# A change to a kernel

A Trainium2 kernel in raw Bass. Each change is traced through the code before it is run; then its result is given, and at the end why.

## The inputs

From the reference program:

~~~python
kernel_name = 'mk_lm_tower_d1_tok_ids1024_r4_9ceb83'
~~~

The reference program's inputs, by name, type and shape:

~~~text
x: int32 [8, 512]
L0_tok_W: float32 [50257, 256]
L0_tok_lora_A: float32 [8, 50257]
L0_tok_lora_B: float32 [256, 8]
L0_attn_W_Q: float32 [16, 256, 1]
L0_attn_W_K: float32 [16, 256, 1]
L0_attn_W_V: float32 [16, 256, 64]
L0_attn_W_O: float32 [256, 64, 16]
L0_ffn_W: float32 [256, 256]
L0_ffn_b: float32 [256]
L0_ffn_lora_down: float32 [4, 100]
L0_ffn_lora_up: float32 [50, 4]
L0_ffn_down_aux: float32 [100, 256]
L0_ffn_up_aux: float32 [256, 50]
~~~

## The kernel

This version passes the check below. Parts that the changes do not touch are left out, as marked.

~~~python
from contextlib import ExitStack
import concourse.bass as bass
from concourse import mybir
F32 = mybir.dt.float32
F32R = mybir.dt.float32r
I32 = mybir.dt.int32
ALU = mybir.AluOpType
ACT = mybir.ActivationFunctionType
P = 128
BATCHES = 8
C = 4
T = C * P
D = 256
KD = D // P
H = 16
E = 64
HE = H * E
PAIRS = HE // P
G = 4
HG = H // G
FEAT = 2
R = 8
COPIES = 4
QKV = HE + 2 * H
THIRD = QKV // 3
VLAST = HE - 2 * THIRD
# ... lines 27 to 33 left out
C_LO_K, C_LO_Q, C_HEAD, C_HALFPI = 3 * P, 3 * P + 1, 3 * P + 2, 3 * P + 2 + HG
C_EPS, C_POWER = C_HALFPI + 1, C_HALFPI + 2
N_CONST = C_POWER + 1
class Batch:
    def __init__(self, fixed, reg=None):
        self.fixed, self.reg = fixed, reg
        self.parity = fixed % 2
    def __add__(self, n):
        return Batch(self.fixed + n, self.reg)
    def times(self, n, k=0):
        v = self.fixed * n + k
        return v if self.reg is None else self.reg * (2 * n) + v
def done(b, per, k):
    return b.times(per, k)
# ... lines 48 to 50 left out
def tower(nc, idx, table, wqkv, wo, wff, ld_t, lu_t, da, ua_t, lb_t, bias, consts, out):
    with ExitStack() as ctx:
# ... lines 53 to 56 left out
        cst = sb("cst", [P, N_CONST])
# ... lines 58 to 62 left out
        wqkv_hi, wqkv_lo = (sb(f"wqkv_{n}", [P, KD, QKV], F32R) for n in ("hi", "lo"))
# ... lines 64 to 70 left out
        h1 = sb("h1", [P, 2, C, D])
        h2 = sb("h2", [P, C, D])
        y1, y2 = sb("y1", [P, C, D]), sb("y2", [P, C, D])
        y1_hi, y1_lo = (sb(f"y1_{n}", [P, KD, T], F32R) for n in ("hi", "lo"))
        y2_hi, y2_lo = (sb(f"y2_{n}", [P, KD, T], F32R) for n in ("hi", "lo"))
        ln = [sb(f"ln{i}", [P, C, 6]) for i in (1, 2)]
        ln_mv = [sb(f"ln_mv{i}", [P, C, 2]) for i in (1, 2)]
        ln_ve = [sb(f"ln_ve{i}", [P, C]) for i in (1, 2)]
        ln_rstd = [sb(f"ln_rstd{i}", [P, C]) for i in (1, 2)]
        V = sb("V", [P, C, HE])
        th = sb("th", [P, C, 2 * H])
# ... lines 82 to 91 left out
        wts = sb("wts", [P, 2, H, P])
        st_mask = sb("st_mask", [P, HG, E])
        st_hi = sb("st_hi", [P, HG * E], F32R)
        st = sb("st", [P, HG * E], F32R)
        at_hi, at_lo = (sb(f"at_{n}", [P, PAIRS, C, P], F32R) for n in ("hi", "lo"))
        outb = sb("outb", [P, 2, C, D])
        raw_qkv = V[:, :, :].rearrange("p c n -> p (c n)")[:, 0:KD * QKV].rearrange("p (k n) -> p k n", k=KD)
        raw = wts[:, :, :, :].rearrange("p a h t -> p (a h t)")
        raw_wo = raw[:, 0:PAIRS * D].rearrange("p (k n) -> p k n", k=PAIRS)
        raw_ff = raw[:, PAIRS * D:(PAIRS + KD) * D].rearrange("p (k n) -> p k n", k=KD)
        small = h2[:, :, :]
        raw_da, raw_ua, raw_lb, low2 = (small[:, i, :] for i in range(4))
# ... lines 104 to 112 stand in the diff
        s_cst, s_idx, s_wqkv, s_wo, s_small = (sem(n) for n in ("cst_loaded", "idx_loaded", "wqkv_loaded", "wo_loaded", "small_loaded"))
        s_zero, s_low, s_whi, s_wdone, s_lb2, s_lbhi = (
            sem(n) for n in ("zeros_ready", "low_rank_mm", "w_hi_ready", "w_ready", "lb2_ready", "lb_hi_ready"))
        s_lowc, s_wff, s_lbs = sem("low_rank_copied"), sem("wff_whole"), sem("lb_stack_ready")
        s_idxc = sem("idx_copied")
        s_gather = [sem(f"gathered{i}") for i in range(2)]
        s_arep, s_atp, s_ahi, s_ast, s_lora, s_h1 = (
            sem(n) for n in ("a_rep_ready", "a_turned", "a_hi_ready", "a_stack_ready", "lora_mm", "h1_ready"))
        s_stats = [sem(f"ln{i}_stats") for i in (1, 2)]
        s_mv = [sem(f"ln{i}_mean_var") for i in (1, 2)]
        s_ve = [sem(f"ln{i}_var_eps") for i in (1, 2)]
        s_rstd = [sem(f"ln{i}_rstd") for i in (1, 2)]
        s_y = [sem(f"y{i}_ready") for i in (1, 2)]
        s_ytp = [sem(f"y{i}_turned") for i in (1, 2)]
        s_yhi = [sem(f"y{i}_hi_ready") for i in (1, 2)]
        s_ylo = [sem(f"y{i}_lo_ready") for i in (1, 2)]
        s_vmm, s_vev, s_fk, s_fq, s_cumk = (
            sem(n) for n in ("qkv_mm", "qkv_copied", "k_features", "q_features", "k_sums_mm"))
        s_krep, s_prod, s_den, s_rden, s_fqn, s_qrep = (
            sem(n) for n in ("k_rep_ready", "den_products", "den_ready", "rden_ready", "fqn_ready", "q_rep_ready"))
        s_ktp, s_khi, s_kmix, s_kgrp = (sem(n) for n in ("k_turned", "k_hi_ready", "k_mix_ready", "k_group_ready"))
        s_qtp, s_qhi, s_qmix, s_qhead, s_qgrp = (
            sem(n) for n in ("q_turned", "q_hi_ready", "q_mix_ready", "q_head_ready", "q_group_ready"))
        s_wmm, s_wts, s_at = sem("weights_mm"), sem("weights_masked"), sem("attention_mm")
        s_stmm, s_stm, s_sthi, s_st = (
            sem(n) for n in ("state_mm", "state_masked", "state_hi_ready", "state_ready"))
        s_athi, s_atlo = sem("at_hi_ready"), sem("at_lo_ready")
        s_omm, s_h2, s_h2b, s_ffmm, s_out = (
# ... lines 141 to 176 left out
        def _(pool):
            def gather(b, fresh=False):
                if not fresh:
                    pool.wait_ge(s_h1, done(b + -2, 2, 2))
                nc.gpsimd.tensor_copy(idx_cur[:, b.parity, :], idx_sb[:, bass.ds(b.times(C), C)]).then_inc(s_idxc, 1)
                pool.wait_ge(s_idxc, done(b, 1, 1))
                nc.gpsimd.tensor_tensor(idx_seen[:, :], idx_cur[:, b.parity, :], idx_cur[:, b.parity, :], ALU.add)
                for c in range(C):
                    pool.indirect_dma_start(
                        out=emb[:, b.parity, c, :], out_offset=None, in_=table,
                        in_offset=bass.IndirectOffsetOnAxis(ap=idx_cur[:, b.parity, c:c + 1], axis=0),
                    ).then_inc(s_gather[b.parity], 16)
            def add_bias(b):
                pool.wait_ge(s_h2, done(b, 2, 2))
                pool.wait_ge(s_stored[b.parity], done_parity(b, 16, 16))
# ... lines 192 to 223 stand in the diff
                return nc.tensor.matmul(*args, skip_group_check=True, **kw)
            def split_mm(dst, lhs, rhs, slabs):
                n = 0
                for k in range(slabs):
                    for x, w in ((0, 0), (1, 0), (0, 1)):
                        last = mm(dst, lhs(x, k), rhs(w, k), start=(n == 0), stop=(n == 3 * slabs - 1))
                        n += 1
                return last
            def low_rank():
                pe.wait_ge(s_small, 16 * SMALL_LOADS)
                mm(misc[0:4, 0:D], raw_ld[0:100, 0:4], raw_da[0:100, :], start=True, stop=True).then_inc(s_low, 1)
                pe.wait_ge(s_lowc, 1)
                mm(misc[0:50, 0:D], raw_lu[0:4, 0:50], low1[0:4, :], start=True, stop=True).then_inc(s_low, 1)
# ... lines 237 to 241 left out
            def turn(src):
                for c in range(C):
                    last = nc.tensor.transpose(misc[:, c * P:(c + 1) * P], src(c), ident)
                return last
            def turn_a(b):
# ... lines 247 to 256 stand in the diff
                last.then_inc(s_lora, 1)
            def turn_y(which, y, b, pair):
                pe.wait_ge(s_y[which], done(b, 2, pair + 1))
                for i in range(2):
                    for k in range(KD):
                        j = k * 2 + i
# ... lines 263 to 287 stand in the diff
                    last.then_inc(s_omm, 1)
            def k_sums(b):
                pe.wait_ge(s_fk, done(b, 1, 1))
                mm(misc[:, 0:C * H * FEAT], causal, fk[:, :, :].rearrange("p c n -> p (c n)"), start=True, stop=False)
                n = H * FEAT
                for c in range(C - 1):
                    later = C - 1 - c
                    last = mm(misc[:, (c + 1) * n:C * n].rearrange("p (c n) -> p c n", n=n), ones,
                              fk[:, c, :].unsqueeze(1).to_broadcast([P, later, n]), start=False, stop=(c == C - 2))
# ... lines 297 to 303 stand in the diff
                turn(lambda c: q_rep[:, c, :]).then_inc(s_qtp, 1)
            def weights(b, c, g):
                n = c * G + g
                if n == 0:
                    pe.wait_ge(s_kgrp, done(b, 1, 1))
                    pe.wait_ge(s_qhead, done(b, 1, 1))
                if n >= 2:
                    pe.wait_ge(s_wts, done(b, C * G, n - 1))
# ... lines 312 to 329 stand in the diff
                    pe.wait_ge(s_stm, done(b, C - 1, c))
                for g in range(G):
                    last = mm(state_ps[32 * g:32 * (g + 1), :], k_rep[:, c, 32 * g:32 * (g + 1)],
                              V[:, c, g * HG * E:(g + 1) * HG * E], start=(c == 0), stop=True,
                              tile_position=(0, 32 * g))
                last.then_inc(s_stmm, 1)
            def attend(b, c, g):
                pe.wait_ge(s_wts, done(b, C * G, c * G + g + 1))
# ... lines 338 to 408 stand in the diff
                    heads_free(b, c, first)
                    if c > 0:
# ... lines 411 to 449 stand in the diff
                    act.wait_ge(s_qrep, done(b + -1, 1, 1))
                for f, ready, o in ((fk, s_fk, H), (fq, s_fq, 0)):
                    pairs = f[:, :, :].rearrange("p c (h f) -> p c h f", f=FEAT)
                    nc.scalar.activation(pairs[:, :, :, 0], th[:, :, o:o + H], ACT.Sin, scale=QUARTER_PI,
                                         bias=cst[:, C_HALFPI:C_HALFPI + 1])
                    nc.scalar.activation(pairs[:, :, :, 1], th[:, :, o:o + H], ACT.Sin,
                                         scale=QUARTER_PI).then_inc(ready, 1)
            def hi_of_misc(turned, ready, mixed_before):
                act.wait_ge(*turned)
                if mixed_before is not None:
                    act.wait_ge(*mixed_before)
                copy(round_hi[:, :], misc).then_inc(ready, 1)
            def k_groups(b):
                act.wait_ge(s_kmix, done(b, 1, 1))
# ... lines 464 to 467 left out
            def q_groups(b):
                act.wait_ge(s_qmix, done(b, 1, 1))
# ... lines 470 to 473 left out
            def y_hi(which, hi, b, pair):
                act.wait_ge(s_ytp[which], done(b, 2, pair + 1))
                copy(hi[:, :, 2 * pair * P:2 * (pair + 1) * P], misc.rearrange("p (k t) -> p k t", k=KD))\
                    .then_inc(s_yhi[which], 1)
            def state_hi(b, c):
                act.wait_ge(s_stm, done(b, C - 1, c + 1))
# ... lines 480 to 486 stand in the diff
            copy(wqkv_hi[:, :, :], raw_qkv).then_inc(s_whi, 1)
            act.wait_ge(s_wo, 16)
            copy(wo_hi[:, :, :], raw_wo).then_inc(s_whi, 1)
            act.wait_ge(s_low, 1)
            copy(low1[0:4, :], misc[0:4, 0:D]).then_inc(s_lowc, 1)
            act.wait_ge(s_low, 2)
            copy(low2[0:50, :], misc[0:50, 0:D]).then_inc(s_lowc, 1)
            act.wait_ge(s_lb2, 1)
            copy(round_hi[:, 0:D], lb2).then_inc(s_lbhi, 1)
# ... lines 496 to 526 stand in the diff
            y_hi(1, y2_hi, e, 1)
        @block.vector
        def _(dve):
            tt = nc.vector.tensor_tensor
            def stack(dst, hi, whole, lo_rows):
                return nc.vector.scalar_tensor_tensor(dst, hi.bitcast(F32), lo_rows, whole, ALU.mult, ALU.add)
            def a_copies(b):
                dve.wait_ge(s_gather[b.parity], done_parity(b, 16 * C, 16 * C))
                if not (b.reg is None and b.fixed == 0):
                    dve.wait_ge(s_atp, done(b + -1, 1, 1))
                nc.vector.tensor_copy(
                    a_rep[:, :, 0:COPIES * R].rearrange("p c (n r) -> p c n r", r=R),
                    emb[:, b.parity, :, D:ROW].unsqueeze(2).to_broadcast([P, C, COPIES, R])).then_inc(s_arep, 1)
            def a_to_stack(b):
                dve.wait_ge(s_ahi, done(b, 1, 1))
                stack(a_stack[:, :], round_hi[:, :], misc, lo_k).then_inc(s_ast, 1)
            def add_lora(b, pair):
# ... lines 544 to 568 stand in the diff
                tt(lo[:, :, t], misc.rearrange("p (k t) -> p k t", k=KD), hi[:, :, t].bitcast(F32),
                   ALU.subtract).then_inc(s_ylo[which], 1)
            def k_copies(b):
                dve.wait_ge(s_fk, done(b, 1, 1))
                nc.vector.tensor_copy(
                    k_rep[:, :, :].rearrange("p c (g n x) -> p (c g) n x", g=G, n=COPIES),
                    fk[:, :, :].rearrange("p c (g x) -> p (c g) x", g=G).unsqueeze(2)
                    .to_broadcast([P, C * G, COPIES, HG * FEAT])).then_inc(s_krep, 1)
            def q_over_den(b):
# ... lines 578 to 580 left out
                tt(flat(prod), flat(fq), misc[:, 0:C * H * FEAT], ALU.mult).then_inc(s_prod, 1)
                dve.wait_ge(s_prod, done(b, 1, 1))
# ... lines 583 to 591 left out
                nc.vector.tensor_copy(
                    q_rep[:, :, :].rearrange("p c (g n x) -> p (c g) n x", g=G, n=COPIES),
                    fqn[:, :, :].rearrange("p c (g x) -> p (c g) x", g=G).unsqueeze(2)
                    .to_broadcast([P, C * G, COPIES, HG * FEAT])).then_inc(s_qrep, 1)
            def k_to_mix(b, first):
                dve.wait_ge(s_khi, done(b, 1, 1))
                if not first:
                    dve.wait_ge(s_kgrp, done(b + -1, 1, 1))
                stack(k_mix[:, :], round_hi[:, :], misc, lo_k).then_inc(s_kmix, 1)
            def q_to_mix(b, first):
                dve.wait_ge(s_qhi, done(b, 1, 1))
                if not first:
                    dve.wait_ge(s_qgrp, done(b + -1, 1, 1))
                stack(q_mix[:, :], round_hi[:, :], misc, lo_q).then_inc(s_qmix, 1)
            def q_heads(b):
                dve.wait_ge(s_qmix, done(b, 1, 1))
                for h in range(HG):
                    last = nc.vector.tensor_scalar(q_head[:, h, :], q_mix[:, :], cst[:, C_HEAD + h:C_HEAD + h + 1],
                                                   None, ALU.mult)
                last.then_inc(s_qhead, 1)
            def add_attention(b, pair):
                dve.wait_ge(s_omm, done(b, 2, pair + 1))
                if pair == 0 and not (b.reg is None and b.fixed == 0):
                    dve.wait_ge(s_h2b, done(b + -1, 1, 1))
                tt(h2[:, 2 * pair:2 * pair + 2, :], h1[:, b.parity, 2 * pair:2 * pair + 2, :], proj_ps[pair],
                   ALU.add).then_inc(s_h2, 1)
            def mask(b, c, g):
                n = c * G + g
                dve.wait_ge(s_wmm, done(b, C * G, n + 1))
                if c >= 2:
                    dve.wait_ge(s_at, done(b, C * G, n - 2 * G + 1))
                tt(wts[:, c % 2, g * HG:(g + 1) * HG, :], ps[:, 5 + n % 2, :].rearrange("p (h t) -> p h t", t=P),
                   causal.unsqueeze(1).to_broadcast([P, HG, P]), ALU.mult).then_inc(s_wts, 1)
            def mask_state(b, c):
                dve.wait_ge(s_stmm, done(b, C - 1, c + 1))
                tt(st_mask[:, :, :], state_ps.rearrange("p (h e) -> p h e", e=E),
                   cst[:, C_HEAD:C_HEAD + HG].unsqueeze(2).to_broadcast([P, HG, E]), ALU.mult).then_inc(s_stm, 1)
            def state_to_stack(b, c):
                dve.wait_ge(s_sthi, done(b, C - 1, c + 1))
# ... lines 631 to 637 stand in the diff
                if pair == 0:
                    dve.wait_ge(s_h2b, done(b, 1, 1))
                o = outb[:, b.parity, 2 * pair:2 * pair + 2, :]
                tt(o, o, misc_pair, ALU.add).then_inc(s_out, 1)
            nc.vector.memset(h2[:, :, :], 0.0).then_inc(s_zero, 1)
# ... lines 643 to 645 left out
            b0 = Batch(0)
# ... lines 647 to 650 left out
            tt(raw_ff, raw_ff, misc_pair, ALU.add).then_inc(s_wff, 1)
            dve.wait_ge(s_lbhi, 1)
            stack(lb_stack[:, :], round_hi[:, 0:D], lb2, lo_q).then_inc(s_lbs, 1)
            for n, (lo, whole, hi) in enumerate(((wqkv_lo, raw_qkv, wqkv_hi), (wo_lo, raw_wo, wo_hi),
                                                 (wff_lo, raw_ff, wff_hi))):
                dve.wait_ge(s_whi, n + 1)
                tt(lo[:, :, :], whole, hi[:, :, :].bitcast(F32), ALU.subtract).then_inc(s_wdone, 1)
            a_copies(b0)
# ... lines 659 to 729 stand in the diff
    row = np.arange(P)
    a[:, C_CAUSAL:C_CAUSAL + P] = row[:, None] <= row[None, :]
    a[:, C_ONES:C_ONES + P] = 1
    a[:, C_IDENT:C_IDENT + P] = np.eye(P)
    copy = row // (HG * FEAT) % COPIES
# ... lines 735 to 742 left out
def kernel(x, L0_tok_W, L0_tok_lora_A, L0_tok_lora_B, L0_attn_W_Q, L0_attn_W_K, L0_attn_W_V, L0_attn_W_O,
# ... lines 744 to 763 left out
    arrays, args = {}, []
    for name, a in layout.items():
        a = np.ascontiguousarray(a)
        arrays[f"in_{name}"] = a
        args.append(nc.dram_tensor(f"in_{name}", a.shape, mybir.dt.from_np(a.dtype), kind="ExternalInput").ap())
    args.append(nc.dram_tensor("out_h", (BATCHES * T, D), F32, kind="ExternalOutput").ap())
# ... lines 770 to 772 left out
~~~

## The check

Each version is built for the chip and then run in the instruction-level simulator with its race detector on. The run must end, and the outputs must be finite and agree with the reference within bounds. A version can fail by a data race, a semaphore race, a deadlock, NaN or inf, wrong values, a read of memory that it has not written, or a refusal by the build. The simulator fills memory that was never written with NaN and refuses most reads of bytes that still belong to an earlier tile.

## Change 1, to the kernel above

~~~diff
--- before.py
+++ after.py
@@ -104,9 +104,10 @@
         small_b = y2[:, :, :]
         raw_ld, raw_lu, low1, lb2 = (small_b[:, i, :] for i in range(4))
         ps = ctx.enter_context(nc.psum_tensor("ps", [P, 8, 512], F32))
-        heads_ps = [ps[:, 0:2, :].rearrange("p a (b t) -> p (a b) t", t=P),
-                    ps[:, 3:5, :].rearrange("p a (b t) -> p (a b) t", t=P)]
-        proj_ps = [ps[:, 3 + i, :].rearrange("p (c n) -> p c n", n=D) for i in range(2)]
+        heads_ps = ps[:, 0:2, :].rearrange("p a (b t) -> p (a b) t", t=P)
+        proj_ps = [ps[:, 4 - i, :].rearrange("p (c n) -> p c n", n=D) for i in range(2)]
+        def third_ps(c, j):
+            return ps[:, 3 + (1 + 3 * c + j) % 2, 0:THIRD]
         state_ps = ps[:, 2, 0:HG * E]
         misc = ps[:, 7, :]
         misc_pair = misc.rearrange("p (c n) -> p c n", n=D)
@@ -192,32 +193,40 @@
                 nc.gpsimd.tensor_tensor(outb[:, b.parity, :, :], h2[:, :, :],
                                         bias_sb[:, :].unsqueeze(1).to_broadcast([P, C, D]),
                                         ALU.add).then_inc(s_h2b, 1)
-            def norm_rstd(which, b):
-                pool.wait_ge(s_mv[which], done(b, 1, 1))
-                cols = [cst[:, i:i + 1].to_broadcast([P, C]) for i in (C_EPS, C_POWER)]
-                nc.gpsimd.tensor_tensor(ln_ve[which][:, :], ln_mv[which][:, :, 1], cols[0],
+            def norm_rstd(which, b, pair):
+                pool.wait_ge(s_mv[which], done(b, 2, pair + 1))
+                c = slice(2 * pair, 2 * pair + 2)
+                cols = [cst[:, i:i + 1].to_broadcast([P, 2]) for i in (C_EPS, C_POWER)]
+                nc.gpsimd.tensor_tensor(ln_ve[which][:, c], ln_mv[which][:, c, 1], cols[0],
                                         ALU.add).then_inc(s_ve[which], 1)
-                pool.wait_ge(s_ve[which], done(b, 1, 1))
-                nc.gpsimd.tensor_tensor(ln_rstd[which][:, :], ln_ve[which][:, :], cols[1],
+                pool.wait_ge(s_ve[which], done(b, 2, pair + 1))
+                nc.gpsimd.tensor_tensor(ln_rstd[which][:, c], ln_ve[which][:, c], cols[1],
                                         ALU.pow).then_inc(s_rstd[which], 1)
             pool.wait_ge(s_idx, 16)
             b0 = Batch(0)
             gather(b0, fresh=True)
             pool.wait_ge(s_small, 16 * SMALL_LOADS)
             pool.wait_ge(s_cst, 16)
-            norm_rstd(0, b0)
+            norm_rstd(0, b0, 0)
+            norm_rstd(0, b0, 1)
             def run(b, first, last):
+                prev, nxt = b + -1, b + 1
                 if not last:
-                    gather(b + 1, fresh=first)
-                if not first:
-                    add_bias(b + -1)
-                    norm_rstd(1, b + -1)
+                    gather(nxt, fresh=first)
+                if not first:
+                    add_bias(prev)
                 if not last:
-                    norm_rstd(0, b + 1)
+                    norm_rstd(0, nxt, 0)
+                if not first:
+                    norm_rstd(1, prev, 0)
+                    norm_rstd(1, prev, 1)
+                if not last:
+                    norm_rstd(0, nxt, 1)
             iterations(pool, run)
             e = Batch(BATCHES - 1)
             add_bias(e)
-            norm_rstd(1, e)
+            norm_rstd(1, e, 0)
+            norm_rstd(1, e, 1)
         @block.tensor
         def _(pe):
             def mm(*args, **kw):
@@ -247,10 +256,7 @@
                 pe.wait_ge(s_arep, done(b, 1, 1))
                 turn(lambda c: a_rep[:, c, :]).then_inc(s_atp, 1)
             def lora(b, pair):
-                if pair == 0:
-                    pe.wait_ge(s_ast, done(b, 1, 1))
-                else:
-                    pe.wait_ge(s_h1, done(b, 2, 1))
+                pe.wait_ge(s_ast, done(b, 1, 1))
                 for i in range(2):
                     t = (2 * pair + i) * P
                     last = mm(misc_pair[:, i, :], a_stack[:, t:t + P], lb_stack[:, :], start=(i == 0), stop=True)
@@ -263,25 +269,25 @@
                         last = nc.tensor.transpose(misc[:, j * P:(j + 1) * P], y[:, 2 * pair + i, k * P:(k + 1) * P],
                                                    ident)
                 last.then_inc(s_ytp[which], 1)
-            def qkv(b, first):
-                parts = (y1_hi, y1_lo)
-                w = (wqkv_hi, wqkv_lo)
-                for c in range(C):
-                    if c % 2 == 0:
-                        pe.wait_ge(s_ylo[0], done(b, 2, c // 2 + 1))
-                    for j in range(3):
-                        if c > 0:
-                            pe.wait_ge(s_vev, done(b, 3 * C, 3 * (c - 1) + j + 1))
-                        elif not first and j < 2:
-                            pe.wait_ge(s_atlo, done(b + -1, C, 3))
-                        elif not first:
-                            pe.wait_ge(s_stm, done(b + -1, C - 1, C - 1))
-                        split_mm(ps[:, j, 0:THIRD], lambda x, k: parts[x][:, k, c * P:(c + 1) * P],
-                                 lambda x, k: w[x][:, k, j * THIRD:(j + 1) * THIRD], KD).then_inc(s_vmm, 1)
+            def qkv(b, c, j, fresh=None):
+                parts, w = (y1_hi, y1_lo), (wqkv_hi, wqkv_lo)
+                n = 3 * c + j
+                if n in (0, 6):
+                    pe.wait_ge(s_ylo[0], done(b, 2, c // 2 + 1))
+                if n >= 2:
+                    pe.wait_ge(s_vev, done(b, 3 * C, n - 1))
+                elif b.reg is None and b.fixed == 1:
+                    pe.wait_ge(s_vev, done(b + -1, 3 * C, 3 * C - 1 + n))
+                elif b.reg is not None or b.fixed > 0:
+                    pe.wait_ge(s_h2, done(b + -2, 2, n + 1))
+                split_mm(third_ps(c, j), lambda x, k: parts[x][:, k, c * P:(c + 1) * P],
+                         lambda x, k: w[x][:, k, j * THIRD:(j + 1) * THIRD], KD).then_inc(s_vmm, 1)
             def out_proj(b, c):
                 parts, w = (at_hi, at_lo), (wo_hi, wo_lo)
-                if c == 0:
-                    pe.wait_ge(s_atlo, done(b, C, C))
+                pe.wait_ge(s_atlo, done(b, C, c + 1))
+                if c % 2 == 0:
+                    pe.wait_ge(s_vev, done(b + 1, 3 * C, 3 * C - 1 + c // 2) if b.reg is not None
+                               or b.fixed < BATCHES - 1 else done(b, 3 * C, 3 * C))
                 last = split_mm(proj_ps[c // 2][:, c % 2, :], lambda x, k: parts[x][:, k, c, :],
                                 lambda x, k: w[x][:, k, :], PAIRS)
                 if c % 2 == 1:
@@ -297,7 +303,6 @@
                 last.then_inc(s_cumk, 1)
             def turn_k(b):
                 pe.wait_ge(s_krep, done(b, 1, 1))
-                pe.wait_ge(s_prod, done(b, 1, 1))
                 turn(lambda c: k_rep[:, c, :]).then_inc(s_ktp, 1)
             def turn_q(b):
                 pe.wait_ge(s_qrep, done(b, 1, 1))
@@ -312,18 +317,16 @@
                 mm(ps[:, 5 + n % 2, :].rearrange("p (h t) -> p h t", t=P), k_group[:, g, c * P:(c + 1) * P],
                    q_head[:, :, c * P:(c + 1) * P], start=True, stop=True).then_inc(s_wmm, 1)
             def heads_free(b, c, first):
-                if c == 0:
-                    pe.wait_ge(s_vev, done(b, 3 * C, 3 * C))
-                elif c == 1 and not first:
-                    pe.wait_ge(s_h2, done(b + -1, 2, 2))
-                elif c >= 2:
-                    pe.wait_ge(s_atlo, done(b, C, c - 1))
+                if c > 0:
+                    pe.wait_ge(s_atlo, done(b, C, c))
+                elif not first:
+                    pe.wait_ge(s_atlo, done(b + -1, C, C))
             def cross(b, c):
                 pe.wait_ge(s_st, done(b, C - 1, c))
                 if c == 1:
                     pe.wait_ge(s_qgrp, done(b, 1, 1))
                 for i in range(PAIRS):
-                    mm(heads_ps[c % 2][:, i, :], st[:, (i % 2) * P:(i % 2 + 1) * P],
+                    mm(heads_ps[:, i, :], st[:, (i % 2) * P:(i % 2 + 1) * P],
                        q_group[:, i // 2, c * P:(c + 1) * P], start=(i % 4 == 0), stop=False)
             def state(b, c):
                 if c > 0:
@@ -338,71 +341,86 @@
                 for h in range(g * HG, (g + 1) * HG):
                     half = slice(64 * (h % 2), 64 * (h % 2) + 64)
                     opens = c == 0 and h % 8 < 2
-                    last = mm(heads_ps[c % 2][half, h // 2, :], V[:, c, h * E:(h + 1) * E], wts[:, c % 2, h, :],
+                    last = mm(heads_ps[half, h // 2, :], V[:, c, h * E:(h + 1) * E], wts[:, c % 2, h, :],
                               start=opens, stop=(h % 8 >= 6))
                 last.then_inc(s_at, 1)
             def ffn(b, pair):
                 parts, w = (y2_hi, y2_lo), (wff_hi, wff_lo)
-                if pair == 0:
-                    pe.wait_ge(s_ylo[1], done(b, 2, 2))
-                else:
-                    pe.wait_ge(s_out, done(b, 2, 1))
+                pe.wait_ge(s_ylo[1], done(b, 2, pair + 1))
                 for i in range(2):
                     t = (2 * pair + i) * P
                     last = split_mm(misc_pair[:, i, :], lambda x, k: parts[x][:, k, t:t + P],
                                     lambda x, k: w[x][:, k, :], KD)
                 last.then_inc(s_ffmm, 1)
+            misc_read = []
+            def with_misc(step, *args, until):
+                if misc_read:
+                    pe.wait_ge(*misc_read.pop())
+                step(*args)
+                misc_read.append(until)
+            def do_turn_a(b):
+                with_misc(turn_a, b, until=(s_ast, done(b, 1, 1)))
+            def do_lora(b, pair):
+                with_misc(lora, b, pair, until=(s_h1, done(b, 2, pair + 1)))
+            def do_turn_y(which, y, b, pair):
+                with_misc(turn_y, which, y, b, pair, until=(s_ylo[which], done(b, 2, pair + 1)))
+            def do_ffn(b, pair):
+                with_misc(ffn, b, pair, until=(s_out, done(b, 2, pair + 1)))
             pe.wait_ge(s_cst, 16)
             low_rank()
+            misc_read.append((s_wff, 1))
+            b0 = Batch(0)
+            do_turn_a(b0)
+            pe.wait_ge(s_lbs, 1)
+            for pair in range(2):
+                do_lora(b0, pair)
+            for pair in range(2):
+                do_turn_y(0, y1, b0, pair)
             pe.wait_ge(s_wdone, 3)
-            b0 = Batch(0)
-            turn_a(b0)
-            lora(b0, 0)
-            lora(b0, 1)
-            pe.wait_ge(s_h1, done(b0, 2, 2))
-            turn_y(0, y1, b0, 0)
-            pe.wait_ge(s_ylo[0], done(b0, 2, 1))
-            turn_y(0, y1, b0, 1)
-            def slot(b, c, second, first, last):
-                if c == 0 and not last:
-                    if not second:
-                        lora(b + 1, 0)
-                    else:
-                        lora(b + 1, 1)
-                if c == 1 and not first:
-                    if not second:
-                        pe.wait_ge(s_h1, done(b + 1, 2, 2)) if not last else pe.wait_ge(s_qmix, done(b, 1, 1))
-                    else:
-                        pe.wait_ge(s_ylo[1], done(b + -1, 2, 1))
-                    turn_y(1, y2, b + -1, int(second))
-                if c == 2 and not first:
-                    ffn(b + -1, int(second))
-                if c == 3 and not last:
-                    if second:
-                        pe.wait_ge(s_ylo[0], done(b + 1, 2, 1))
-                    elif not first:
-                        pe.wait_ge(s_out, done(b + -1, 2, 2))
-                    else:
-                        pe.wait_ge(s_h1, done(b + 1, 2, 2))
-                    turn_y(0, y1, b + 1, int(second))
+            for c in range(C - 1):
+                for j in range(3):
+                    qkv(b0, c, j)
+            def between(b, c, g, first, last):
+                prev, nxt = b + -1, b + 1
+                if not last:
+                    if (c, g) == (0, 1):
+                        do_lora(nxt, 1)
+                    if (c, g) == (0, 3):
+                        do_turn_y(0, y1, nxt, 0)
+                    if c > 0 and g == 1:
+                        qkv(nxt, c - 1, 0)
+                    if (c, g) == (2, 1):
+                        do_turn_y(0, y1, nxt, 1)
+                    if c > 0 and g == 3:
+                        qkv(nxt, c - 1, 1)
+                        qkv(nxt, c - 1, 2)
+                if not first:
+                    if (c, g) == (1, 3):
+                        do_turn_y(1, y2, prev, 0)
+                    if (c, g) == (2, 3):
+                        do_turn_y(1, y2, prev, 1)
+                    if (c, g) == (3, 1):
+                        do_ffn(prev, 0)
+                    if (c, g) == (3, 3):
+                        do_ffn(prev, 1)
             def run(b, first, last):
-                qkv(b, first)
-                if not first:
-                    out_proj(b + -1, 0)
-                    out_proj(b + -1, 1)
-                pe.wait_ge(s_ylo[0], done(b, 2, 2))
-                k_sums(b)
-                if not first:
-                    out_proj(b + -1, 2)
-                turn_k(b)
-                if not first:
-                    out_proj(b + -1, 3)
-                pe.wait_ge(s_kmix, done(b, 1, 1))
+                prev = b + -1
+                for j in range(3):
+                    qkv(b, C - 1, j)
+                if not first:
+                    out_proj(prev, 0)
+                with_misc(k_sums, b, until=(s_prod, done(b, 1, 1)))
+                if not first:
+                    out_proj(prev, 1)
+                with_misc(turn_k, b, until=(s_kmix, done(b, 1, 1)))
+                if not first:
+                    out_proj(prev, 2)
+                with_misc(turn_q, b, until=(s_qmix, done(b, 1, 1)))
+                if not first:
+                    out_proj(prev, 3)
                 if not last:
-                    turn_a(b + 1)
-                    pe.wait_ge(s_ast, done(b + 1, 1, 1))
-                turn_q(b)
-                pe.wait_ge(s_qmix, done(b, 1, 1))
+                    do_turn_a(b + 1)
+                    do_lora(b + 1, 0)
                 weights(b, 0, 0)
                 weights(b, 0, 1)
                 for c in range(C):
@@ -411,39 +429,34 @@
                         cross(b, c)
                     if c < C - 1:
                         state(b, c)
-                    weights(b, c, 2)
-                    attend(b, c, 0)
-                    weights(b, c, 3)
-                    attend(b, c, 1)
-                    slot(b, c, False, first, last)
-                    if c < C - 1:
-                        weights(b, c + 1, 0)
-                    attend(b, c, 2)
-                    if c < C - 1:
-                        weights(b, c + 1, 1)
-                    attend(b, c, 3)
-                    slot(b, c, True, first, last)
+                    for g in range(G):
+                        if g < 2:
+                            weights(b, c, g + 2)
+                        elif c < C - 1:
+                            weights(b, c + 1, g - 2)
+                        attend(b, c, g)
+                        between(b, c, g, first, last)
+                pe.wait_ge(*misc_read.pop())
             iterations(pe, run)
             e = Batch(BATCHES - 1)
             for c in range(C):
                 out_proj(e, c)
-            turn_y(1, y2, e, 0)
-            pe.wait_ge(s_ylo[1], done(e, 2, 1))
-            turn_y(1, y2, e, 1)
-            ffn(e, 0)
-            ffn(e, 1)
+            for pair in range(2):
+                do_turn_y(1, y2, e, pair)
+            for pair in range(2):
+                do_ffn(e, pair)
         @block.scalar
         def _(act):
             def copy(dst, src):
                 return nc.scalar.activation(dst, src, ACT.Copy)
-            def v_copy(b, c):
-                for j in range(3):
-                    act.wait_ge(s_vmm, done(b, 3 * C, 3 * c + j + 1))
-                    if j < 2:
-                        copy(V[:, c, j * THIRD:(j + 1) * THIRD], ps[:, j, 0:THIRD]).then_inc(s_vev, 1)
-                    else:
-                        copy(V[:, c, 2 * THIRD:HE], ps[:, 2, 0:VLAST])
-                        nc.scalar.activation(th[:, c, :], ps[:, 2, VLAST:THIRD], ACT.Tanh).then_inc(s_vev, 1)
+            def v_copy(b, c, j):
+                act.wait_ge(s_vmm, done(b, 3 * C, 3 * c + j + 1))
+                src = third_ps(c, j)
+                if j < 2:
+                    copy(V[:, c, j * THIRD:(j + 1) * THIRD], src).then_inc(s_vev, 1)
+                else:
+                    copy(V[:, c, 2 * THIRD:HE], src[:, 0:VLAST])
+                    nc.scalar.activation(th[:, c, :], src[:, VLAST:THIRD], ACT.Tanh).then_inc(s_vev, 1)
             def features(b):
                 act.wait_ge(s_vev, done(b, 3 * C, 3 * C))
                 if not (b.reg is None and b.fixed == 0):
@@ -480,7 +493,7 @@
                 copy(st_hi[:, :], st_mask[:, :, :].rearrange("p h e -> p (h e)")).then_inc(s_sthi, 1)
             def heads_hi(b, c):
                 act.wait_ge(s_at, done(b, C * G, (c + 1) * G))
-                copy(at_hi[:, :, c, :], heads_ps[c % 2]).then_inc(s_athi, 1)
+                copy(at_hi[:, :, c, :], heads_ps).then_inc(s_athi, 1)
             act.wait_ge(s_cst, 16)
             nc.scalar.activation(rden[:, 0:1], cst[:, 0:1], ACT.Silu)
             act.wait_ge(s_wqkv, 16)
@@ -496,31 +509,38 @@
             act.wait_ge(s_wff, 1)
             copy(wff_hi[:, :, :], raw_ff).then_inc(s_whi, 1)
             b0 = Batch(0)
-            hi_of_misc((s_atp, 1), s_ahi, (s_wdone, 3))
+            hi_of_misc((s_atp, 1), s_ahi, (s_lbs, 1))
             y_hi(0, y1_hi, b0, 0)
             y_hi(0, y1_hi, b0, 1)
+            for c in range(C - 1):
+                for j in range(3):
+                    v_copy(b0, c, j)
             def run(b, first, last):
-                for c in range(C):
-                    v_copy(b, c)
+                prev, nxt = b + -1, b + 1
+                for j in range(3):
+                    v_copy(b, C - 1, j)
                 features(b)
                 hi_of_misc((s_ktp, done(b, 1, 1)), s_khi, (s_ast, done(b, 1, 1)))
                 k_groups(b)
+                hi_of_misc((s_qtp, done(b, 1, 1)), s_qhi, (s_kmix, done(b, 1, 1)))
                 if not last:
-                    hi_of_misc((s_atp, done(b + 1, 1, 1)), s_ahi, (s_kmix, done(b, 1, 1)))
-                hi_of_misc((s_qtp, done(b, 1, 1)), s_qhi, (s_ast, done(b + 1, 1, 1)) if not last else None)
+                    hi_of_misc((s_atp, done(nxt, 1, 1)), s_ahi, (s_qmix, done(b, 1, 1)))
                 q_groups(b)
                 for c in range(C):
                     if c < C - 1:
                         state_hi(b, c)
-                    if c == 1 and not first:
-                        y_hi(1, y2_hi, b + -1, 0)
-                    if c == 3 and not last:
-                        y_hi(0, y1_hi, b + 1, 0)
+                    if c > 0 and not last:
+                        v_copy(nxt, c - 1, 0)
+                    if c == 2 and not last:
+                        y_hi(0, y1_hi, nxt, 1)
                     heads_hi(b, c)
-                    if c == 1 and not first:
-                        y_hi(1, y2_hi, b + -1, 1)
-                    if c == 3 and not last:
-                        y_hi(0, y1_hi, b + 1, 1)
+                    if c == 0 and not last:
+                        y_hi(0, y1_hi, nxt, 0)
+                    if c > 0 and not last:
+                        v_copy(nxt, c - 1, 1)
+                        v_copy(nxt, c - 1, 2)
+                    if c in (1, 2) and not first:
+                        y_hi(1, y2_hi, prev, c - 1)
             iterations(act, run)
             e = Batch(BATCHES - 1)
             y_hi(1, y2_hi, e, 0)
@@ -544,25 +564,25 @@
                 dve.wait_ge(s_lora, done(b, 2, pair + 1))
                 tt(h1[:, b.parity, 2 * pair:2 * pair + 2, :], emb[:, b.parity, 2 * pair:2 * pair + 2, 0:D],
                    misc_pair, ALU.add).then_inc(s_h1, 1)
-            def norm_stats(which, x, ready, b):
+            def norm_stats(which, x, ready, b, pair):
                 dve.wait_ge(*ready)
-                for c in range(C):
+                tiles = range(2 * pair, 2 * pair + 2)
+                for c in tiles:
                     last = nc.vector.bn_stats(ln[which][:, c, :], x[:, c, :])
                 last.then_inc(s_stats[which], 1)
                 dve.wait_ge(s_cst, 16)
-                dve.wait_ge(s_stats[which], done(b, 1, 1))
-                for c in range(C):
+                dve.wait_ge(s_stats[which], done(b, 2, pair + 1))
+                for c in tiles:
                     last = nc.vector.bn_aggr(ln_mv[which][:, c, :], ln[which][:, c, :])
                 last.then_inc(s_mv[which], 1)
-            def norm_apply(which, x, y, b):
-                dve.wait_ge(s_rstd[which], done(b, 1, 1))
+            def norm_apply(which, x, y, b, pair):
+                dve.wait_ge(s_rstd[which], done(b, 2, pair + 1))
                 if not (b.reg is None and b.fixed == 0):
-                    dve.wait_ge(s_ytp[which], done(b + -1, 2, 2))
-                for c in range(C):
+                    dve.wait_ge(s_ytp[which], done(b + -1, 2, pair + 1))
+                for c in range(2 * pair, 2 * pair + 2):
                     last = nc.vector.tensor_scalar(y[:, c, :], x[:, c, :], ln_mv[which][:, c, 0:1],
                                                    ln_rstd[which][:, c:c + 1], ALU.subtract, ALU.mult)
-                    if c % 2 == 1:
-                        last.then_inc(s_y[which], 1)
+                last.then_inc(s_y[which], 1)
             def y_lo(which, hi, lo, b, pair):
                 dve.wait_ge(s_yhi[which], done(b, 2, pair + 1))
                 t = slice(2 * pair * P, 2 * (pair + 1) * P)
@@ -631,7 +651,7 @@
                 stack(st[:, :], st_hi[:, :], st_mask[:, :, :].rearrange("p h e -> p (h e)"), lo_k).then_inc(s_st, 1)
             def heads_lo(b, c):
                 dve.wait_ge(s_athi, done(b, C, c + 1))
-                tt(at_lo[:, :, c, :], heads_ps[c % 2], at_hi[:, :, c, :].bitcast(F32), ALU.subtract)\
+                tt(at_lo[:, :, c, :], heads_ps, at_hi[:, :, c, :].bitcast(F32), ALU.subtract)\
                     .then_inc(s_atlo, 1)
             def add_ffn(b, pair):
                 dve.wait_ge(s_ffmm, done(b, 2, pair + 1))
@@ -659,71 +679,84 @@
             a_to_stack(b0)
             add_lora(b0, 0)
             add_lora(b0, 1)
-            norm_stats(0, h1[:, 0, :, :], (s_h1, 2), b0)
-            norm_apply(0, h1[:, 0, :, :], y1, b0)
-            y_lo(0, y1_hi, y1_lo, b0, 0)
-            y_lo(0, y1_hi, y1_lo, b0, 1)
+            for pair in range(2):
+                norm_stats(0, h1[:, 0, :, :], (s_h1, pair + 1), b0, pair)
+            for pair in range(2):
+                norm_apply(0, h1[:, 0, :, :], y1, b0, pair)
+            for pair in range(2):
+                y_lo(0, y1_hi, y1_lo, b0, pair)
+            def between(b, c, g, first, last):
+                prev, nxt = b + -1, b + 1
+                if c < C - 1 and g == 1:
+                    mask_state(b, c)
+                if c > 0 and g == 1:
+                    heads_lo(b, c - 1)
+                if c < C - 1 and g == 2:
+                    state_to_stack(b, c)
+                if not last:
+                    x = h1[:, nxt.parity, :, :]
+                    if (c, g) == (0, 1):
+                        norm_stats(0, x, (s_h1, done(nxt, 2, 1)), nxt, 0)
+                    if (c, g) == (0, 3):
+                        add_lora(nxt, 1)
+                        norm_apply(0, x, y1, nxt, 0)
+                    if (c, g) == (1, 1):
+                        y_lo(0, y1_hi, y1_lo, nxt, 0)
+                    if (c, g) == (1, 3):
+                        norm_stats(0, x, (s_h1, done(nxt, 2, 2)), nxt, 1)
+                    if (c, g) == (2, 1):
+                        norm_apply(0, x, y1, nxt, 1)
+                    if (c, g) == (2, 2):
+                        y_lo(0, y1_hi, y1_lo, nxt, 1)
+                if not first:
+                    if (c, g) == (0, 3):
+                        norm_stats(1, h2, (s_h2, done(prev, 2, 1)), prev, 0)
+                    if (c, g) == (1, 2):
+                        norm_stats(1, h2, (s_h2, done(prev, 2, 2)), prev, 1)
+                    if (c, g) == (1, 3):
+                        norm_apply(1, h2, y2, prev, 0)
+                    if (c, g) == (2, 2):
+                        y_lo(1, y2_hi, y2_lo, prev, 0)
+                    if (c, g) == (2, 3):
+                        norm_apply(1, h2, y2, prev, 1)
+                    if (c, g) == (3, 1):
+                        y_lo(1, y2_hi, y2_lo, prev, 1)
+                    if (c, g) == (3, 3):
+                        add_ffn(prev, 0)
             def run(b, first, last):
                 prev, nxt = b + -1, b + 1
+                k_copies(b)
+                q_over_den(b)
+                if not first:
+                    add_attention(prev, 0)
+                k_to_mix(b, first)
+                q_to_mix(b, first)
+                q_heads(b)
+                if not first:
+                    add_attention(prev, 1)
                 if not last:
                     a_copies(nxt)
-                if not first:
-                    add_attention(prev, 0)
-                k_copies(b)
-                q_over_den(b)
-                k_to_mix(b, first)
-                if not last:
                     a_to_stack(nxt)
-                if not first:
-                    add_attention(prev, 1)
-                q_to_mix(b, first)
-                q_heads(b)
+                    add_lora(nxt, 0)
                 for c in range(C):
-                    mask(b, c, 0)
-                    mask(b, c, 1)
-                    if c < C - 1:
-                        mask_state(b, c)
-                    if c > 0:
-                        heads_lo(b, c - 1)
-                    if c == 0 and not first:
-                        norm_stats(1, h2, (s_h2, done(prev, 2, 2)), prev)
-                    if c == 1 and not last:
-                        add_lora(nxt, 1)
-                    if c == 2 and not first:
-                        y_lo(1, y2_hi, y2_lo, prev, 1)
-                    if c == 3 and not first:
-                        add_ffn(prev, 1)
-                    mask(b, c, 2)
-                    if c < C - 1:
-                        state_to_stack(b, c)
-                    mask(b, c, 3)
-                    if c == 0 and not last:
-                        add_lora(nxt, 0)
-                    if c == 0 and not first:
-                        norm_apply(1, h2, y2, prev)
-                    if c == 1 and not first:
-                        y_lo(1, y2_hi, y2_lo, prev, 0)
-                    if c == 1 and not last:
-                        norm_stats(0, h1[:, nxt.parity, :, :], (s_h1, done(nxt, 2, 2)), nxt)
-                    if c == 2 and not first:
-                        add_ffn(prev, 0)
-                    if c == 2 and not last:
-                        norm_apply(0, h1[:, nxt.parity, :, :], y1, nxt)
-                    if c == 3 and not last:
-                        y_lo(0, y1_hi, y1_lo, nxt, 0)
+                    for g in range(G):
+                        mask(b, c, g)
+                        between(b, c, g, first, last)
                 heads_lo(b, C - 1)
-                if not last:
-                    y_lo(0, y1_hi, y1_lo, nxt, 1)
+                if not first:
+                    add_ffn(prev, 1)
             iterations(dve, run)
             e = Batch(BATCHES - 1)
-            add_attention(e, 0)
-            add_attention(e, 1)
-            norm_stats(1, h2, (s_h2, done(e, 2, 2)), e)
-            norm_apply(1, h2, y2, e)
-            y_lo(1, y2_hi, y2_lo, e, 0)
-            y_lo(1, y2_hi, y2_lo, e, 1)
-            add_ffn(e, 0)
-            add_ffn(e, 1)
+            for pair in range(2):
+                add_attention(e, pair)
+            for pair in range(2):
+                norm_stats(1, h2, (s_h2, done(e, 2, pair + 1)), e, pair)
+            for pair in range(2):
+                norm_apply(1, h2, y2, e, pair)
+            for pair in range(2):
+                y_lo(1, y2_hi, y2_lo, e, pair)
+            for pair in range(2):
+                add_ffn(e, pair)
 def constants():
     import numpy as np
     a = np.zeros((P, N_CONST), np.float32)
~~~

### Trace

1. The hunks, in order.
   - PSUM views: `heads_ps` becomes one view of banks 0-1, `proj_ps[i]` is bank 4-i, and `third_ps(c, j)` alternates between banks 3 and 4. `state_ps` stays in bank 2 and `misc` in bank 7.
   - Pool: `norm_rstd` works per pair, and `run` is reordered.
   - PE `lora`, `qkv`, `out_proj`: new waits on `s_ast`, `s_vev`, `s_h2`, `s_atlo`.
   - PE `turn_k`: its `s_prod` wait is removed.
   - PE `heads_free`, `cross`, `attend`: one heads buffer, new `s_atlo` counts.
   - PE `ffn`, `with_misc`, `between`, `run`: misc ownership is passed through `misc_read`, and qkv of the next batch moves into the current one.
   - ACT: `v_copy` takes j and moves in the same way, and the `round_hi` order changes.
   - DVE: norms per pair, a new `between`, a reordered `run` and a new tail.

2. Banks 3 and 4. With n = 3c+j, `third_ps` gives n=0 bank 4, n=1 bank 3, n=10 bank 4, n=11 bank 3. For n>=2 the wait is `s_vev` at n-1, which is the copy of third n-2, the last user of that bank. For batch 1, n=0 waits for 11 (third 10, bank 4) and n=1 for 12 (third 11, bank 3). For batch 2, n=0 waits for `s_h2` done(0, 2, 1), the read of `proj_ps[0]` in bank 4. `out_proj(prev, 0)` waits for current-batch `s_vev` count 11, and `out_proj(prev, 2)` for 12. The counts match the banks.

3. V has one buffer. Could `v_copy(nxt, 0, 0)` overwrite V[:, 0] while `attend(b, 0, 3)` reads it? ACT waits for `s_vmm`, incremented by `qkv(nxt, 0, 0)`, which PE issues at (1, 1), after every attend of c=0. The Trainium skill's TensorE page states that matmuls start and complete in program order, so that increment follows the reads. V is covered.

4. misc and `round_hi`. In `run`, `k_sums` is released by `s_prod`, `turn_k` by `s_kmix`, `turn_q` by `s_qmix`, `turn_a` by `s_ast`, and lora 0 by `s_h1`. `turn_k` now gets its removed `s_prod` wait from `misc_read.pop()`. ACT's `round_hi` writes wait in turn for `s_ast` of b, `s_kmix` and `s_qmix`, each being the previous reader. In the prologue `(s_lbs, 1)` covers the read by the `lb_stack` instruction. These agree.

5. Norm order. DVE issues stats as norm 0 nxt pair 0 at (0,1), norm 1 prev pair 0 at (0,3), norm 1 prev pair 1 at (1,2), and norm 0 nxt pair 1 at (1,3). Pool handles the same sequence: `norm_rstd(0, nxt, 0)`, `(1, prev, 0)`, `(1, prev, 1)`, `(0, nxt, 1)`. The per-pair counts done(b, 2, pair+1) match one increment per call.

6. Single heads buffer, batch 0, c=0. PE issues `weights` 0 and 1, passes `heads_free(b, 0, first)` without a wait, then `state(b, 0)` raises `s_stmm` to 1. DVE at (0, 1) runs `mask_state(b, 0)`, needing `s_stmm` >= 1. It passes, `s_stm` becomes 1, and ACT's `state_hi` follows. At (0, 2) `state_to_stack` passes. During g=2 and g=3 PE issues `weights(b, 1, 0)` and `weights(b, 1, 1)`, then finishes the attends, so `s_at` reaches 4 and ACT's `heads_hi(b, 0)` can raise `s_athi` to 1.

7. Batch 0, c=1 on PE. The printed order is `heads_free(b, c, first)`, then `if c > 0:` `cross(b, c)`, then `if c < C - 1:` `state(b, c)`. `heads_free` now has `if c > 0: pe.wait_ge(s_atlo, done(b, C, c))`, which needs `s_atlo` >= 1. The only increment of `s_atlo` is in `heads_lo`, and its first call must be `heads_lo(b, 0)`. PE cannot issue `state(b, 1)` before that.

8. Batch 0, c=1 on DVE. `mask(b, 1, 0)` and `mask(b, 1, 1)` wait for `s_wmm` 5 and 6. Both products were already issued at the end of c=0. Then `between(b, 1, 1, ...)` begins:
   - `if c < C - 1 and g == 1: mask_state(b, c)`
   - `if c > 0 and g == 1: heads_lo(b, c - 1)`

   `mask_state(b, 1)` starts with `dve.wait_ge(s_stmm, done(b, C - 1, c + 1))`, i.e. `s_stmm` >= 2. `s_stmm` holds 1, and its second increment is the last matmul of `state(b, 1)`.

9. Is there another route to either count? `s_stmm` is raised only by `last.then_inc(s_stmm, 1)` in `state`, once per call. `s_atlo` is raised once per `heads_lo`, and in the new DVE code that call appears only at g == 1 with c > 0 and after the loop as `heads_lo(b, C - 1)`. So PE waits for `heads_lo(0, 0)`, which sits behind `mask_state(0, 1)` in DVE's stream, and that waits for `state(0, 1)`, which sits behind PE's wait. The cycle closes. Formerly the c == 1 wait was on `s_h2` of the previous batch and absent on the first, and c = 2 needed only `s_atlo` count 1, so two heads buffers kept this cycle open.

10. Could an earlier stall or race come before it? In the prologue, `qkv(b0, 0..2)` alternates with `v_copy` on ACT, and the first two thirds have fresh banks. `do_lora(nxt, 1)` at (0, 1) needs `s_h1` from `add_lora(nxt, 0)`, placed before DVE's c loop. `do_turn_y(0, y1, nxt, 0)` at (0, 3) needs DVE's (0, 3) work, whose mask input is already issued. The printed lines up to c=1 proceed.

11. Weighing: banks, V, misc and norms are covered by their waits. The PE/DVE cycle at the first c=1 does not depend on timing and occurs in batch 0, before any output is stored. The forecast is a deadlock: PE held at `s_atlo` >= 1 and DVE at `s_stmm` >= 2.

Verdict before the run: it deadlocks (chance of passing: 2 in 100).

### Result

The version deadlocked.

~~~text
DeadlockException: Deadlock detected!
simulate(): machine quiescent with 27 timeline(s) still parked — deadlock:
  core 0 I-152: parked on SemWait { wait: SyncWait { sync_type: semaphore, id: 125, ant_name: Some("ln1_mean_var"), wait_mode: sem_ge_imm, wait_value: Some(4), wait_reg: None }, receive_overhead_ns: 35 }
  core 0 I-2294: parked on SemWait { wait: SyncWait { sync_type: semaphore, id: 163, ant_name: Some("state_masked"), wait_mode: sem_ge_imm, wait_value: Some(2), wait_reg: None }, receive_overhead_ns: 8 }
[cut]
~~~

## Trying a fix

Steps 7 to 9 found it; the cut message's `state_masked` 2 is ACT behind that cycle, `ln1_mean_var` 4 is Pool. `heads_lo` must precede `mask_state`. Same slip at (2, 2): `y_lo(0, ..., nxt, 1)` needs PE's turn, whose `misc_read` wait needs the later `y_lo(1, ..., prev, 0)`; (2, 1) frees it.

~~~diff
--- before.py
+++ after.py
@@ -688,8 +688,8 @@
             def between(b, c, g, first, last):
                 prev, nxt = b + -1, b + 1
+                if c > 0 and g == 1:
+                    heads_lo(b, c - 1)
                 if c < C - 1 and g == 1:
                     mask_state(b, c)
-                if c > 0 and g == 1:
-                    heads_lo(b, c - 1)
                 if c < C - 1 and g == 2:
                     state_to_stack(b, c)
@@ -716,5 +716,5 @@
                     if (c, g) == (1, 3):
                         norm_apply(1, h2, y2, prev, 0)
-                    if (c, g) == (2, 2):
+                    if (c, g) == (2, 1):
                         y_lo(1, y2_hi, y2_lo, prev, 0)
                     if (c, g) == (2, 3):
~~~

`heads_lo(b, c - 1)` needs only the attends of the previous c and ACT's copy, so PE passes `heads_free` and issues `state(b, c)`. At (2, 1) `y_lo(1, ..., prev, 0)` needs only the turn that PE issued at (1, 3), so `misc` is released for the next turn. No count changes. The risk is a further ordering fault in later batches or the tail, or one resting on a left-out line; a walk through the printed waits finds none. Chance of passing: 88 in 100.

The patched version stopped with an error in the simulator.

~~~text
ValueError: sem-ge-reg wait on semaphore #134 (y2_turned) compares with register DVE_tmp_2968 = -1, which the hardware reads as unsigned 4294967295. A wait value must be between 0 and 2147483647.
~~~

### A second try, on top of the first

The first cycle is gone: the run passed batch 0, and a fault that it hid now shows. Batch 1's (2, 2) is still untested. `y2_turned` is `s_ytp[1]`, on which DVE waits in `norm_apply`. The guard skips only a batch with `reg is None` and `fixed == 0`; batch 1 is likely the loop's first, so its `prev` is batch 0 held in a register. `done(b + -1, 2, pair + 1)` is then 2 * (-1) + 1 = -1 for pair 0. The old count `done(b + -1, 2, 2)` gave 0; change 1's per-pair count set this off. A repair must never give a negative count: waiting for both turns of the previous batch, which PE issues in its previous pass, does so for either pair. Other printed register counts, such as `qkv`'s on `s_h2` and `add_attention`'s on `s_h2b`, start at 0 or above.

~~~diff
--- before.py
+++ after.py
@@ -579,5 +579,5 @@
                 dve.wait_ge(s_rstd[which], done(b, 2, pair + 1))
                 if not (b.reg is None and b.fixed == 0):
-                    dve.wait_ge(s_ytp[which], done(b + -1, 2, pair + 1))
+                    dve.wait_ge(s_ytp[which], done(b + -1, 2, 2))
                 for c in range(2 * pair, 2 * pair + 2):
                     last = nc.vector.tensor_scalar(y[:, c, :], x[:, c, :], ln_mv[which][:, c, 0:1],
~~~

For batch 0 in the register form the count becomes 0, and for later batches it covers the old one. Both turns of the previous batch precede PE's current pass, and both precede the tail too, so the stronger wait closes no cycle. Later increments come from the same PE stream, after the counted ones. What remains is a fault beyond (1, 3) of batch 1, or in a left-out line such as `iterations`; the printed waits show none. Chance of passing: 88 in 100.

The patched version passed the check.

The pass confirms the three edits together; the patched version was not run on a chip, and no hunk was tested alone. The cycle at (2, 2) was read from the code: no run printed here stopped at it. The patch cures the faults. The stronger `s_ytp` count holds back nothing new: `y_lo` for pair 1 of the previous batch already follows both turns. That the loop starts at batch 1 rests on left-out lines. The first try's walk through the printed waits missed that `norm_apply`'s count could become -1.

## Why change 1 failed

The deciding rule comes from the code: each engine's stream meets its waits in order, so the drain of a single buffer must be issued before a wait on work that the producer issues behind its own wait for that buffer. Before the change, two head buffers let c = 1 start without `s_atlo`. A chip would hang too, since these are real semaphore waits.

The same rule decides the `misc` handover at (2, 2).

The second run's fault has its own rule: a count computed from a batch number has to be non-negative for the first batch that reaches it in register form, because the guard on `b.reg is None` does not skip that batch. The old count came out at exactly 0 there and so protected the line; the per-pair count fell below it.

The trace in hindsight. The forecast of a deadlock was right, by the right cause; steps 7 to 9 decided it.

Step 11 is false in "banks, V, misc and norms are covered by their waits". For misc, PE's wait for `s_ylo[1]` >= 1 in batch 1 closes a second cycle with Vector's order at (2, 2). Step 4 looked only at the prologue and the head of `run` and did not trace the chain through `between`. For norms, step 5 matched counts to increments but did not evaluate the previous-batch count of `norm_apply` for batch 0 in register form.

The patched version has neither fault. Its pass also raises no objection to the bank counts of step 2, which settles nothing about the chip.

To carry over. When a double buffer becomes single and its reuse wait tightens, check on the draining engine's queue that the drain of the previous chunk is issued before anything that needs work which the producer issues behind that reuse wait. Do the same for each handover of a shared bank such as `misc`, in a middle batch too. When a count is split per pair, evaluate it for the first batch that reaches it through a register: it may fall below 0.
